# A change to a kernel

A Trainium2 kernel in raw Bass. Each change is traced through the code before it is run; then its result is given, and at the end why.

## The inputs

From the reference program:

~~~python
kernel_name = 'mk_adaln_ffn_d1_seqx_r8_f2ea4c'
~~~

The reference program's inputs, by name, type and shape:

~~~text
x: float32 [32, 32, 256]
itok_B_0_6: int32 [32]
L0_cond_W: float32 [256, 256]
L0_cond_A: float32 [8, 16, 256]
L0_cond_Bm: float32 [8, 256, 16]
L0_cond_scalings: float32 [8]
L0_ffn_w_gate: float32 [8, 256]
L0_ffn_w1: float32 [8, 704, 256]
L0_ffn_w2: float32 [8, 256, 704]
L0_ffn_w3: float32 [8, 704, 256]
~~~

## The kernel

This version passes the check below. Parts that the changes do not touch are left out, as marked.

~~~python
from contextlib import ExitStack
import concourse.bass as bass
from concourse import mybir
P = 128
TOKENS = 1024
DIM = 256
KC = DIM // P
HALF = 512
HALVES = TOKENS // HALF
BATCH, SEQ = 32, 32
ADAPTERS, RANK = 8, 16
EXPERTS = 8
HIDDEN = 704
FULL = HIDDEN // P
TAIL = HIDDEN - FULL * P
TILES = TOKENS // P
PAIRS = EXPERTS // 2
TOP = 2
IN_HALF = TILES // HALVES
ITEM_COLS = 2 * KC * P
TAILS_AT = FULL * ITEM_COLS
DOWN_AT = TAILS_AT + KC * 2 * TAIL
W_COLS = DOWN_AT + FULL * DIM
STACK_AT = W_COLS
HI_COLS = W_COLS + DIM
SLOT_COLS = HI_COLS + W_COLS
RING = 4
RING_SHIFT = 2
PIECES = [slice(0, 2 * ITEM_COLS), slice(2 * ITEM_COLS, DOWN_AT), slice(DOWN_AT, W_COLS)]
HI_PIECES = [PIECES[0], PIECES[1], slice(DOWN_AT, HI_COLS)]
RAW_LOADS = [16, 16, 48]
PK_A = 0
PK_W = PK_A + KC * P
PK_B = PK_W + KC * DIM
PK_G = PK_B + DIM
PK_S = PK_G + KC * EXPERTS
PK_COLS = PK_S + 1
SLOTS = (TOP * TOKENS + EXPERTS * (P - 1)) // P
STEPS = 3
ITEMS = SLOTS * STEPS
WIDTH = [4 * P, 4 * P, 3 * P]
UNITS = [2 * P, 2 * P, P + TAIL]
CHOICES = TOP * TILES
SELECTED = 1
GU_BANKS = 4
HBUFS = 3
WARM_UP = 11
DIRECT = 2
SENT = SLOTS - DIRECT
PER_WORD = 6
WORDS = (SLOTS + 1) // PER_WORD
BITS = 4
LATE_SLOTS = (1,)
CLEAR = SLOTS - HI_COLS // DIM
FETCHED = {2: (CLEAR, 10), 3: (10, 14), 4: (14, 18), 5: (18, 20), 6: (20, 21), 7: (21, SLOTS)}
SHARED_AT = {8: 2, 13: 3}
PACE = 44
SHARES_AT = ITEMS - 22
SHARE_PARTS = 6
SHARES_BEHIND = 12
STAGED = 1
STAGED_LOW = 3
Q_IN = 128.0
LUT_MIN = -128.0
EXP_POLY = [1.2659316303564871e-11, 9.735014572243017e-09, 6.169693278934574e-06,
            0.0031588352285325527, 1.2130615711212158, 310.5437927246094, 39749.59375]
KEY_OFFSET = 8.0 * (1 - LUT_MIN / 2)
ROUND_SIGNED = 1.5 * 2.0 ** 23
ROUND_POSITIVE = 2.0 ** 23
ALU = mybir.AluOpType
ACT = mybir.ActivationFunctionType
# ... lines 72 to 77 left out
AX_X = mybir.AxisListType.X
def moe_kernel(nc, x_dram, pack_dram, idx_dram, w_dram, wtail_dram, comb_dram, out_dram):
    c_dram = nc.dram_tensor("cond_rows", (TOKENS, DIM), F32, kind="Internal").ap()
    y_dram = nc.dram_tensor("expert_rows", (TOP * TOKENS + SLOTS * P, DIM), F32, kind="Internal").ap()
    share_dram = nc.dram_tensor("shares", (P * TOP * TILES, 1), F32, kind="Internal").ap()
    with ExitStack() as ctx:
        def sb(name, shape, dt=F32):
            return ctx.enter_context(nc.sbuf_tensor(name, shape, dt))
        def ps(name):
            return ctx.enter_context(nc.psum_tensor(name, [P, HALF], F32))
        def sem(name):
            return ctx.enter_context(nc.semaphore(name))
        zeros = sb("zeros", [P, P], F32R)
        ident = sb("ident", [P, P])
        before = sb("before", [P, P], F16)
# ... lines 93 to 97 left out
        slot_no = sb("slot_no", [1, SLOTS + 1, EXPERTS])
# ... lines 99 to 105 left out
        masked = sb("masked", [P, TOP, TILES * EXPERTS])
        filled = sb("filled", [P, EXPERTS])
        based = sb("based", [P, EXPERTS, EXPERTS])
        base_of = sb("base_of", [P, EXPERTS])
        first_pos = sb("first_pos", [P, TILES])
        ends = sb("ends", [P, EXPERTS])
        ends_i = sb("ends_i", [P, EXPERTS], I32)
        at_slot = sb("at_slot", [1, SLOTS + 1, EXPERTS])
        slot_f = sb("slot_f", [1, SLOTS + 1])
        slot_w = sb("slot_w", [1, SLOTS + 1])
        words_f = sb("words_f", [1, WORDS])
        words = sb("words", [1, WORDS], I32)
        digits = sb("digits", [1, SLOTS + 1])
# ... lines 119 to 141 left out
        xs_hi = [sb(f"xs_hi{i}", [P, KC * P], F32R) for i in range(2)]
        xs_lo = [sb(f"xs_lo{i}", [P, KC * P], F32R) for i in range(2)]
# ... lines 144 to 150 left out
        with ExitStack() as early:
            def sb_early(name, shape, dt=F32):
                return early.enter_context(nc.sbuf_tensor(name, shape, dt))
# ... lines 154 to 167 left out
        with ExitStack() as under:
            at_low = ((STAGED_LOW + RING_SHIFT) % RING) * SLOT_COLS + HI_COLS
            under.enter_context(nc.sbuf_tensor("under_raw_low", [P, at_low], F32))
            raw_low = under.enter_context(nc.sbuf_tensor("raw_low", [P, W_COLS], F32))
# ... lines 172 to 185 left out
        ya = ps("ya")
        xt = ps("xt")
# ... lines 188 to 212 left out
        c_out = sem("c_out")
        c_stored = sem("c_stored")
        dve_step = sem("dve_step")
        picked_ready = sem("picked_ready")
        ranks_done = sem("ranks_done")
        hot_ready = sem("hot_ready")
        picks_ready = sem("picks_ready")
        src_done = sem("src_done")
        src_ready = sem("src_ready")
        dst_ready = sem("dst_ready")
        slots_ready = sem("slots_ready")
        rows_in = [sem(f"rows_in{s}") for s in range(SLOTS)]
        whi_ready = sem("whi_ready")
        stage_in = [sem(f"stage_in{k}") for k in range(len(PIECES))]
        raw_low_in = [sem(f"raw_low_in{k}") for k in range(len(PIECES))]
        raw_free = [sem(f"raw_free{k}") for k in range(len(PIECES) - 1)]
        second_ready = sem("second_ready")
# ... lines 230 to 233 left out
        xt_done = sem("xt_done")
        xs_hi_ready = sem("xs_hi_ready")
        xs_lo_ready = sem("xs_lo_ready")
# ... lines 237 to 259 left out
        def tok_of(h):
            return slice(h * HALF, (h + 1) * HALF)
        def as_f32(ap):
            return ap.bitcast(F32)
        def ring_at(e):
            return ((e + RING_SHIFT) % RING) * SLOT_COLS
        def hi_part(e, cols):
            return w_all[:, ring_at(e) + cols.start:ring_at(e) + cols.stop]
        def lo_part(e, cols):
            return w_all[:, ring_at(e) + HI_COLS + cols.start:ring_at(e) + HI_COLS + cols.stop]
        def stack_part(e, part):
            return w_all[part, ring_at(e) + STACK_AT:ring_at(e) + STACK_AT + DIM]
        def from_raw(e):
            return stage if e == STAGED else raw_low if e == STAGED_LOW else raw
        def raw_tail(e, part=slice(0, P)):
            return raw_low_tail[part, :] if e == STAGED_LOW else from_raw(e)[part, W_COLS:HI_COLS]
        def landed_of(e):
            return stage_in if e == STAGED else raw_low_in if e == STAGED_LOW else raw_in
        def in_raw_before(e):
            return 0 if e == STAGED + 1 else STAGED_LOW - 1 if e == STAGED_LOW + 1 else e - 1
        def turn_of(e):
            return 0 if e in (STAGED, STAGED_LOW) else e - (e > STAGED) - (e > STAGED_LOW)
        def turned_at(s):
            return 2 if s + 1 in LATE_SLOTS else 1
        LOW_HALF = slice(0, TAIL)
        def step_of(i):
            return i // STEPS, i % STEPS
        c_bank = [gu[t // 2][:, (t % 2) * DIM:(t % 2 + 1) * DIM] for t in range(TILES)]
        g_at = ya[:, 256:256 + (KC + 1) * EXPERTS]
        logits_at = [ya[:, :], xt[:, :]]
        turned_logits = ht[0][:, 0:2 * TILES * EXPERTS]
# ... lines 291 to 294 left out
        def _(sp):
            for kc in range(KC):
                sp.dma_start(x[:, kc, 0:HALF], x_dram[:, kc, 0:HALF]).then_inc(x_in[kc], 16)
            sp.dma_start(x[:, :, HALF:], x_dram[:, :, HALF:]).then_inc(x_in[2], 16)
            def raw_weights(e):
                landed = landed_of(e)
                for k, cols in enumerate(PIECES):
                    if turn_of(e) and k < 2:
                        sp.wait_ge(raw_free[k], turn_of(e))
                    elif turn_of(e):
                        sp.wait_ge(w_ready, in_raw_before(e) + 1)
                    if e == STAGED + 1 and k == 1:
                        sp.wait_ge(rows_in[1], 16)
                    sp.dma_start(from_raw(e)[:, cols], w_dram[e, :, cols]).then_inc(landed[k], 16)
                for half in range(2):
                    sp.dma_start(raw_tail(e, slice(half * TAIL, (half + 1) * TAIL)),
                                 wtail_dram[e // 2, (e % 2) * TAIL:(e % 2 + 1) * TAIL, :]).then_inc(landed[2], 16)
            raw_weights(0)
            raw_weights(1)
            raw_weights(2)
            sp.wait_ge(xt_done, 1)
            raw_weights(STAGED_LOW)
            sp.wait_ge(zeros_ready, 1)
            sp.wait_ge(w_ready, STAGED + 1)
            sp.dma_start(y_dram[0:TOP * TOKENS, :].rearrange("(p r) (h d) -> p (r h) d", p=P, h=KC),
                         as_f32(zeros[:, :]).unsqueeze(1).broadcast_to(
                             [P, TOP * TILES * KC, P])).then_inc(rows_zeroed, 16)
            for e in range(4, EXPERTS):
                raw_weights(e)
            sp.wait_ge(w_ready, EXPERTS)
            sp.dma_start(x_back, x_dram[:, :, :]).then_inc(x_back_in, 16)
            sp.wait_ge(scattered, 16 * SENT)
            back = y_dram[0:TOP * TOKENS, :].rearrange("(k h p t) d -> k h p t d", k=TOP, h=HALVES, p=P)
            for h in range(HALVES):
                for k in range(TOP):
                    sp.dma_start(y_back[:, k, h * IN_HALF:(h + 1) * IN_HALF, :], back[k, h]).then_inc(y_in[h], 16)
            for b in range(KC * HALVES):
                sp.wait_ge(out_ready, b + 1)
                h, c = b // KC, b % KC
                sp.dma_start(out_dram[:, c, tok_of(h)], out_sb[:, c, tok_of(h)]).then_inc(out_stored, 16)
            sp.wait_ge(out_stored, 16 * KC * HALVES)
        @block.gpsimd
        def _(pool):
            nc.gpsimd.memset(as_f32(zeros[:, :]), 0.0).then_inc(zeros_ready, 1)
            nc.gpsimd.memset(as_f32(g_both[:, :, :]), 0.0).then_inc(zeros_ready, 1)
            nc.gpsimd.memset(ident[:, :], 0.0).then_inc(pool_step, 1)
            nc.gpsimd.memset(before[:, :], 1.0).then_inc(pool_step, 1)
            nc.gpsimd.memset(lower[:, :, :], float(P)).then_inc(pool_step, 1)
            nc.gpsimd.iota(adapter_i[:, :], [[0, 1]], base=0, channel_multiplier=1)
            pool.wait_ge(pool_step, 3)
            nc.gpsimd.affine_select(out=ident[:, :], in_=ident[:, :], compare_op=ALU.not_equal, fill=1.0, base=0,
                                    pattern=[[-1, P]], channel_multiplier=1).then_inc(consts_ready, 1)
# ... lines 347 to 364 left out
                           allow_small_or_imprecise_dtypes=True)
            for i in range(PER_WORD):
                nc.gpsimd.memset(digits[:, :].rearrange("p (w i) -> p w i", i=PER_WORD)[:, :, i:i + 1],
                                 float(1 << (BITS * i)))
            nc.gpsimd.iota(slot_no[:, :, :], [[1, SLOTS + 1], [0, EXPERTS]], base=0, channel_multiplier=0,
                           allow_small_or_imprecise_dtypes=True).then_inc(consts_ready, 1)
            def gather(s):
                nc.gpsimd.indirect_dma_start(
                    out=rows[:, s, :], out_offset=None, in_=c_dram[:, :],
                    in_offset=bass.IndirectOffsetOnAxis(ap=src_i[:, s:s + 1], axis=0)).then_inc(rows_in[s], 16)
            def low(e, k):
                cols = PIECES[k]
                return nc.gpsimd.tensor_tensor(lo_part(e, cols), from_raw(e)[:, cols], as_f32(hi_part(e, cols)),
                                               ALU.subtract)
            def tail_low(e):
                stack = stack_part(e, LOW_HALF)
                return nc.gpsimd.tensor_tensor(stack, raw_tail(e, LOW_HALF), as_f32(stack), ALU.subtract)
            pool.wait_ge(src_ready, 1)
            pool.wait_ge(c_stored, 16 * (TILES // 2))
            for s in range(1, CLEAR):
                gather(s)
            def scatter(s):
                pool.wait_ge(dst_ready, 1)
                pool.wait_ge(rows_zeroed, 16)
                pool.wait_ge(y_out, s + 1)
                nc.gpsimd.indirect_dma_start(
                    out=y_dram[:, :], out_offset=bass.IndirectOffsetOnAxis(ap=dst_i[:, s:s + 1], axis=0),
                    in_=rows[:, s, :], in_offset=None).then_inc(scattered, 16)
            def fetch(e, n):
                if FETCHED[e][0] + n < FETCHED[e][1]:
                    gather(FETCHED[e][0] + n)
            pool.wait_ge(w_ready, 2)
            for e in (2, 3):
                for k in range(len(PIECES) - 1):
                    pool.wait_ge(whi_ready, len(PIECES) * e + k + 1)
                    ins = low(e, k)
                    if from_raw(e) is raw:
                        ins.then_inc(raw_free[k], 1)
                    fetch(e, k)
                for n in range(2, 4):
                    fetch(e, n)
                pool.wait_ge(whi_ready, len(PIECES) * (e + 1))
                pool.wait_ge(third_ready, e - 1)
                tail_low(e).then_inc(w_ready, 1)
            steps = 0
            for e in range(RING, EXPERTS):
                pool.wait_ge(slots_ready, 1)
                last = nc.gpsimd.value_load(ends_i[0:1, e - RING:e - RING + 1], min_val=1, max_val=SLOTS)
                pool.wait_ge(down_done, last * STEPS)
                pool.sem_inc(ring_free, 1)
                pool.wait_ge(ring_free, e - RING + 1)
                def high(k):
                    pool.wait_ge(raw_in[k], RAW_LOADS[k] * (turn_of(e) + 1))
                    nc.gpsimd.tensor_copy(hi_part(e, HI_PIECES[k]), raw[:, HI_PIECES[k]]).then_inc(whi_step, 1)
# ... lines 419 to 449 left out
        def _(act):
# ... lines 451 to 454 left out
            def copy(out, in_):
                return nc.scalar.activation(out, in_, ACT.Copy)
            def expert_hi(e, k):
                act.wait_ge(landed_of(e)[k], RAW_LOADS[k] * (turn_of(e) + 1))
                if k == 2 and e == STAGED_LOW:
                    copy(hi_part(e, PIECES[k]), from_raw(e)[:, PIECES[k]])
                    copy(stack_part(e, slice(0, P)), raw_tail(e)).then_inc(whi_ready, 1)
                else:
                    copy(hi_part(e, HI_PIECES[k]), from_raw(e)[:, HI_PIECES[k]]).then_inc(whi_ready, 1)
            def c_copy(b):
                act.wait_ge(c_done, b + 1)
                copy(c_rows[:, 2 * b:2 * b + 2, :].rearrange("p t d -> p (t d)"), gu[b][:, :]).then_inc(c_out, 1)
                act.wait_ge(c_out, b + 1)
                h, at = 2 * b // IN_HALF, 2 * b % IN_HALF
                act.dma_start(c_dram.rearrange("(h p t) d -> p h t d", h=HALVES, p=P)[:, h, at:at + 2, :],
                              c_rows[:, 2 * b:2 * b + 2, :]).then_inc(c_stored, 16)
            act.wait_ge(pack_a_in, 16)
            copy(pk_hi[:, 0:PK_W], pack[:, 0:PK_W]).then_inc(pk_hi_ready, 1)
            for kc in range(KC):
                act.wait_ge(x_in[kc], 16)
                copy(x_hi[:, kc, 0:HALF], x[:, kc, 0:HALF]).then_inc(x_hi_ready, 1)
            act.wait_ge(x_in[2], 16)
            copy(x_hi[:, :, HALF:], x[:, :, HALF:]).then_inc(x_hi_ready, 1)
            act.wait_ge(turned, 1)
            copy(w_t[:, :, :, :].rearrange("p a b c -> p (a b c)"), xt[:, :]).then_inc(turned_out, 1)
            act.wait_ge(turned, 2)
            copy(b_t[:, :, :].rearrange("p a b -> p (a b)"), gu[3][:, 0:DIM]).then_inc(turned_out, 1)
            act.wait_ge(xa_masked, 1)
            copy(xa_hi[0][:, :], xa[0][:, :]).then_inc(xa_hi_ready, 1)
            expert_hi(0, 0)
            act.wait_ge(g_done, 1)
            act.wait_ge(zeros_ready, 2)
            copy(g_both[:, :, 0:EXPERTS], g_at.rearrange("p (c e) -> p c e", e=EXPERTS)).then_inc(g_hi_ready, 1)
            act.wait_ge(xa_masked, 2)
            copy(xa_hi[1][:, :], xa[1][:, :]).then_inc(xa_hi_ready, 1)
            act.wait_ge(pack_in, 16)
            copy(pk_hi[:, PK_W:], pack[:, PK_W:PK_G]).then_inc(pk_hi_ready, 1)
            for h in range(HALVES):
                act.wait_ge(logits_made, h + 1)
                copy(logits[:, tok_of(h)], logits_at[h]).then_inc(logits_out, 1)
            expert_hi(0, 1)
            c_copy(0)
            c_copy(1)
            expert_hi(0, 2)
            expert_hi(1, 0)
            c_copy(2)
            c_copy(3)
            expert_hi(1, 1)
            expert_hi(1, 2)
            def silu(i):
                s, j = step_of(i)
                act.wait_ge(gu_done, i + 1)
                bank = gu[i % GU_BANKS]
                if j < 2:
                    nc.scalar.activation(sg[i % 2][:, :].rearrange("p (a b) -> p a b", b=P),
                                         bank[:, :].rearrange("p (a k b) -> p a k b", k=2, b=P)[:, :, 0, :],
                                         ACT.Silu).then_inc(silu_done, 1)
                else:
                    nc.scalar.activation(sg[i % 2][:, 0:P], bank[:, 0:P], ACT.Silu)
                    nc.scalar.activation(sg[i % 2][:, P:P + TAIL], bank[:, 2 * P:2 * P + TAIL],
                                         ACT.Silu).then_inc(silu_done, 1)
            def slot_hi(s):
                act.wait_ge(xt_done, s + 1)
                copy(xs_hi[s % 2][:, :], xt[:, 0:DIM]).then_inc(xs_hi_ready, 1)
            def hidden_hi(i):
                act.wait_ge(ht_done, i + 1)
                copy(h_hi[i % HBUFS][:, :], ht[i % 2][:, 0:2 * P]).then_inc(h_hi_ready, 1)
            def scale_first(b):
                act.wait_ge(y_in[2 * b // IN_HALF], 16 * TOP)
                for t in (2 * b, 2 * b + 1):
                    nc.scalar.activation(y_back[:, 0, t, :], y_back[:, 0, t, :], ACT.Copy,
                                         scale=weight[:, t:t + 1]).then_inc(y1_scaled, 1)
            def direct_hi(s):
                act.wait_ge(down_done, STEPS * (s + 1))
                act.wait_ge(share_in, 16 * DIRECT)
                nc.scalar.activation(y_hi[:, s - SENT, :], ya[:, 0:DIM], ACT.Copy,
                                     scale=share[:, s - SENT:s - SENT + 1]).then_inc(y_hi_ready, 1)
            slot_hi(0)
            for i in range(ITEMS + 1):
                s, j = step_of(i)
                if i < ITEMS:
                    silu(i)
                if j == turned_at(s) and s + 1 < SLOTS:
                    slot_hi(s + 1)
# ... lines 539 to 545 left out
                if 6 <= i < 9:
                    if i == 7:
                        act.wait_ge(c_stored, 16 * (TILES // 2))
                    expert_hi(3, i - 6)
                if i == SHARES_AT + SHARE_PARTS:
                    act.wait_ge(weight_ready, 1)
                    for k in range(TOP):
                        act.dma_start(share_dram[k * TOKENS:(k + 1) * TOKENS, :].rearrange(
# ... lines 554 to 562 left out
        def _(dve):
            steps = [0]
            def chain(ins):
                steps[0] += 1
                ins.then_inc(dve_step, 1)
                dve.wait_ge(dve_step, steps[0])
            def beside(ins):
                steps[0] += 1
                ins.then_inc(dve_step, 1)
            def pk_lo_part(cols, count):
                dve.wait_ge(pk_hi_ready, count)
                nc.vector.tensor_tensor(pk_lo[:, cols], pack[:, cols], as_f32(pk_hi[:, cols]),
                                        ALU.subtract).then_inc(pk_lo_ready, 1)
            def x_lo_part(kc, tok, count):
                dve.wait_ge(x_hi_ready, count)
                nc.vector.tensor_tensor(x_lo[:, kc, tok], x[:, kc, tok], as_f32(x_hi[:, kc, tok]),
                                        ALU.subtract).then_inc(x_lo_ready, 1)
            nb = HALF // SEQ
            def mask_part(h):
                dve.wait_ge(xa_done, h + 1)
                nc.vector.tensor_tensor(
                    xa[h][:, :].rearrange("p (b s) -> p b s", s=SEQ),
                    ht[h][:, :].rearrange("p (b s) -> p b s", s=SEQ),
                    adapter_mask[:, h * nb:(h + 1) * nb].unsqueeze(2).broadcast_to([P, nb, SEQ]),
                    ALU.mult).then_inc(xa_masked, 1)
            def xa_lo_part(h):
                dve.wait_ge(xa_hi_ready, h + 1)
                nc.vector.tensor_tensor(xa_lo[h][:, :], xa[h][:, :], as_f32(xa_hi[h][:, :]),
                                        ALU.subtract).then_inc(xa_lo_ready, 1)
            def first_lo(half):
                cols = slice(half * ITEM_COLS, (half + 1) * ITEM_COLS)
                dve.wait_ge(whi_ready, 1)
                return nc.vector.tensor_tensor(lo_part(0, cols), raw[:, cols], as_f32(hi_part(0, cols)), ALU.subtract)
# ... lines 596 to 617 left out
            def full(i):
                return rt[:, i, :]
            def by_tile(ap):
                return ap.rearrange("p (t e) -> p t e", e=EXPERTS)
            def spread(i):
                return rs[:, i, :].unsqueeze(2).broadcast_to([P, TILES, EXPERTS])
            z, key, other, poly, extra = range(5)
            most, key_1, key_2, total = range(4)
            dve.wait_ge(logits_done, 1)
            chain(nc.vector.tensor_reduce(
                by_tile(full(z)),
# ... lines 629 to 632 left out
            chain(nc.vector.tensor_scalar(full(z), full(z), LUT_MIN, -LUT_MIN / 2, ALU.max, ALU.add))
            dve.wait_ge(consts_ready, 2)
            chain(nc.vector.scalar_tensor_tensor(full(key), full(z), float(EXPERTS), tie[:, :], ALU.mult, ALU.add))
            chain(nc.vector.tensor_reduce(rs[:, key_1, :], by_tile(full(key)), AX_X, ALU.max))
# ... lines 637 to 642 left out
            chain(nc.vector.tensor_tensor(by_tile(mask[:, 1, :]), by_tile(full(key)), spread(key_2), ALU.is_equal))
            dve.wait_ge(ranks_done, 1)
            chain(nc.vector.scalar_tensor_tensor(first_pos[:, :], by_tile(ranks[:, 0:rank_cols])[:, :, 0], 1.0,
                                                 picked[:, 0:TILES, 0], ALU.add, ALU.mult))
            nc.vector.tensor_tensor(picks, row_no[:, :].unsqueeze(1).broadcast_to([P, TILES, P]),
                                    first_pos[:, :].unsqueeze(2).broadcast_to([P, TILES, P]),
                                    ALU.is_equal).then_inc(picks_ready, 1)
            chain(nc.vector.tensor_scalar(filled[:, :], ranks[:, rank_cols:rank_cols + EXPERTS], 1.0 / P,
                                          (P - 1.0) / (2 * P), ALU.mult, ALU.add))
            chain(nc.vector.tensor_scalar(filled[:, :], filled[:, :], ROUND_POSITIVE, ROUND_POSITIVE,
                                          ALU.add, ALU.subtract))
            chain(nc.vector.scalar_tensor_tensor(
                based[:, :, :], filled[:, :].unsqueeze(1).broadcast_to([P, EXPERTS, EXPERTS]), 1.0,
                lower[:, :, :], ALU.max, ALU.mult))
            chain(nc.vector.tensor_reduce(base_of[:, :], based[:, :, :], AX_X, ALU.add))
            chain(nc.vector.tensor_tensor(by_tile(full(other)), by_tile(ranks[:, 0:rank_cols]),
                                          base_of[:, :].unsqueeze(1).broadcast_to([P, TILES, EXPERTS]), ALU.add))
            chain(nc.vector.tensor_tensor(masked[:, :, :], mask[:, :, :],
                                          full(other).unsqueeze(1).broadcast_to([P, TOP, TILES * EXPERTS]), ALU.mult))
            with nc.allow_low_precision(reason="positions are whole numbers below 2944"):
                chain(nc.vector.tensor_reduce(pos[:, :],
# ... lines 664 to 669 left out
                                           ALU.is_equal))
            chain(nc.vector.tensor_tensor(hot_r[:, :, :], iota_r[:, :, :],
                                          row_of[:, :].unsqueeze(1).broadcast_to([P, P, CHOICES]), ALU.is_equal))
            nc.vector.tensor_tensor(tok_s[:, :, :], hot_s[:, :, :],
                                    token_id[:, :].unsqueeze(1).broadcast_to([P, SLOTS + 1, CHOICES]),
                                    ALU.mult).then_inc(hot_ready, 1)
            beside(nc.vector.scalar_tensor_tensor(ends[:, :], filled[:, :], 1.0, filled[:, :], ALU.max, ALU.max))
            dve.wait_ge(dve_step, steps[0])
            chain(nc.vector.scalar_tensor_tensor(ends[:, :], base_of[:, :], 1.0 / P, ends[:, :], ALU.mult, ALU.add))
            beside(nc.vector.tensor_copy(ends_i[:, :], ends[:, :]))
            chain(nc.vector.tensor_tensor(at_slot[:, :, :],
                                          ends[0:1, :].unsqueeze(1).broadcast_to([1, SLOTS + 1, EXPERTS]),
                                          slot_no[:, :, :], ALU.is_le))
            chain(nc.vector.tensor_reduce(slot_f[:, :], at_slot[:, :, :], AX_X, ALU.add))
            chain(nc.vector.tensor_scalar(slot_f[:, :], slot_f[:, :], 1.0, float(EXPERTS), ALU.add, ALU.min))
            chain(nc.vector.tensor_tensor(slot_w[:, :], slot_f[:, :], digits[:, :], ALU.mult))
            chain(nc.vector.tensor_reduce(words_f[:, :], slot_w[:, :].rearrange("p (w i) -> p w i", i=PER_WORD),
                                          AX_X, ALU.add))
            nc.vector.tensor_copy(words[:, :], words_f[:, :]).then_inc(slots_ready, 1)
            def tokens_of_rows():
                dve.wait_ge(src_done, 1)
                chain(nc.vector.tensor_copy(code[:, :], ht[1][:, 0:SLOTS + 1]))
                chain(nc.vector.tensor_scalar(second[:, :], code[:, :], TOKENS + 0.5, float(TOKENS),
                                              ALU.is_gt, ALU.mult))
                chain(nc.vector.scalar_tensor_tensor(token[:, :], code[:, :], 1.0, second[:, :],
                                                     ALU.max, ALU.subtract))
                nc.vector.tensor_scalar(src_i[:, :], token[:, :], 1.0, None, ALU.subtract).then_inc(src_ready, 1)
            def destinations():
                chain(nc.vector.scalar_tensor_tensor(spare[:, :], code[:, :], 0.0, spare_row[:, :],
                                                     ALU.is_equal, ALU.mult))
                nc.vector.scalar_tensor_tensor(dst_i[:, :], code[:, :], 1.0, spare[:, :],
                                               ALU.subtract, ALU.add).then_inc(dst_ready, 1)
                last = slice(SENT, SLOTS)
                beside(nc.vector.scalar_tensor_tensor(place[:, :], code[:, last], 1.0, second[:, last],
                                                      ALU.subtract, ALU.subtract))
                nc.vector.tensor_scalar(share_at[:, :], code[:, last], 1.0, 1.0,
                                        ALU.max, ALU.subtract).then_inc(share_at_ready, 1)
            def expert_lo(e, k):
                cols = PIECES[k]
                dve.wait_ge(whi_ready, len(PIECES) * e + k + 1)
                return nc.vector.tensor_tensor(lo_part(e, cols), from_raw(e)[:, cols], as_f32(hi_part(e, cols)),
                                               ALU.subtract)
            parts = [slice(0, 512), slice(512, 1024), slice(1024, 1536), slice(1536, 2048), slice(2048, DOWN_AT)]
            def second_lo(n):
                dve.wait_ge(whi_ready, len(PIECES) * STAGED + (1 if n < 2 else 2))
                return nc.vector.tensor_tensor(lo_part(STAGED, parts[n]), stage[:, parts[n]],
                                               as_f32(hi_part(STAGED, parts[n])), ALU.subtract)
            def expert_tail_lo(e):
                stack = stack_part(e, LOW_HALF)
                return nc.vector.tensor_tensor(stack, raw_tail(e, LOW_HALF), as_f32(stack), ALU.subtract)
            def slot_lo(s):
                dve.wait_ge(xs_hi_ready, s + 1)
                nc.vector.tensor_tensor(xs_lo[s % 2][:, :], xt[:, 0:DIM],
                                        as_f32(xs_hi[s % 2][:, :]), ALU.subtract).then_inc(xs_lo_ready, 1)
            def hidden(i):
                s, j = step_of(i)
                dve.wait_ge(silu_done, i + 1)
                bank = gu[i % GU_BANKS]
                if j < 2:
                    nc.vector.tensor_tensor(hid[i % HBUFS][:, :].rearrange("p (a b) -> p a b", b=P),
                                            bank[:, :].rearrange("p (a k b) -> p a k b", k=2, b=P)[:, :, 1, :],
                                            sg[i % 2][:, :].rearrange("p (a b) -> p a b", b=P),
                                            ALU.mult).then_inc(hid_done, 1)
                else:
                    nc.vector.tensor_tensor(hid[i % HBUFS][:, 0:P], bank[:, P:2 * P], sg[i % 2][:, 0:P], ALU.mult)
                    nc.vector.tensor_tensor(
                        hid[i % HBUFS][:, P:2 * P].rearrange("p (a b) -> p a b", b=TAIL),
                        bank[:, 2 * P + TAIL:3 * P].unsqueeze(1).broadcast_to([P, 2, TAIL]),
                        sg[i % 2][:, P:P + TAIL].unsqueeze(1).broadcast_to([P, 2, TAIL]),
                        ALU.mult).then_inc(hid_done, 1)
            def hidden_lo(i):
                dve.wait_ge(h_hi_ready, i + 1)
                nc.vector.tensor_tensor(h_lo[i % HBUFS][:, :], ht[i % 2][:, 0:2 * P], as_f32(h_hi[i % HBUFS][:, :]),
                                        ALU.subtract).then_inc(h_lo_ready, 1)
            def slot_out(s):
                if s < SENT:
                    dve.wait_ge(down_done, STEPS * (s + 1))
                    nc.vector.tensor_copy(rows[:, s, :], ya[:, 0:DIM]).then_inc(y_out, 1)
                else:
                    dve.wait_ge(y_hi_ready, s - SENT + 1)
                    nc.vector.scalar_tensor_tensor(y_lo[:, s - SENT, :], ya[:, 0:DIM],
                                                   share[:, s - SENT:s - SENT + 1], as_f32(y_hi[:, s - SENT, :]),
                                                   ALU.mult, ALU.subtract).then_inc(y_out, 1)
            def mix(b):
                for t in (2 * b, 2 * b + 1):
                    dve.wait_ge(y1_scaled, t + 1)
                    nc.vector.scalar_tensor_tensor(y_back[:, 1, t, :], y_back[:, 1, t, :],
                                                   weight[:, TILES + t:TILES + t + 1], y_back[:, 0, t, :],
                                                   ALU.mult, ALU.add).then_inc(mixed, 1)
            def weights_of_choices(part):
                by_choice = weight[:, :].rearrange("p (k t) -> p k t", t=TILES)
# ... lines 761 to 786 left out
                if part == 5:
                    chain(nc.vector.reciprocal(rs[:, total, :], weight_sum[:, :]))
                    nc.vector.tensor_tensor(by_choice, by_choice,
                                            rs[:, total, :].unsqueeze(1).broadcast_to([P, TOP, TILES]),
                                            ALU.mult).then_inc(weight_ready, 1)
            expert_lo(0, 1).then_inc(raw_free[1], 1)
            expert_lo(0, 2)
            slot_lo(0)
            tokens_of_rows()
            expert_tail_lo(0).then_inc(w_ready, 1)
            second_lo(0)
            for i in range(ITEMS + 2):
                s, j = step_of(i)
                if i < ITEMS:
                    hidden(i)
                if i == 0:
# ... lines 803 to 805 left out
                if i == ITEMS:
                    dve.wait_ge(weight_ready, 1)
                    mix(0)
                    mix(1)
# ... lines 810 to 828 left out
            mix(3)
            dve.wait_ge(x_back_in, 16)
            for b in range(KC * HALVES):
                h, c = b // KC, b % KC
                dve.wait_ge(joined, b + 1)
                nc.vector.tensor_tensor(out_sb[:, c, tok_of(h)], gu[b][:, :], x_back[:, c, tok_of(h)],
                                        ALU.add).then_inc(out_ready, 1)
        @block.tensor
        def _(pe):
# ... lines 838 to 841 left out
            def small(at, width, kc_step, kc):
                cols = slice(at + kc * kc_step, at + kc * kc_step + width)
                return pk_hi[:, cols], pk_lo[:, cols]
            def adapters_hi(h):
                tok = tok_of(h)
                for kc in range(KC):
                    w_h, w_l = small(PK_A, P, P, kc)
                    pe.wait_ge(x_hi_ready, kc + 1 if h == 0 else KC + 1)
                    if h == kc == 0:
                        pe.wait_ge(pk_hi_ready, 1)
                    nc.tensor.matmul(ht[h][:, :], w_h, x_hi[:, kc, tok], start=kc == 0, stop=False)
                    if h == kc == 0:
                        pe.wait_ge(pk_lo_ready, 1)
                    nc.tensor.matmul(ht[h][:, :], w_l, x_hi[:, kc, tok], start=False, stop=False)
            def adapters_lo(h):
                tok = tok_of(h)
                for kc in range(KC):
                    pe.wait_ge(x_lo_ready, kc + 1 if h == 0 else KC + 1)
                    last = nc.tensor.matmul(ht[h][:, :], small(PK_A, P, P, kc)[0], x_lo[:, kc, tok],
                                            start=False, stop=kc == KC - 1)
                last.then_inc(xa_done, 1)
# ... lines 863 to 875 left out
            def router_of_x():
                pe.wait_ge(turned_out, 2)
                for c in range(KC + 1):
                    for oc in range(KC):
                        w_c = w_t[:, oc, c, :] if c < KC else b_t[:, oc, :]
                        last = nc.tensor.matmul(g_at[:, c * EXPERTS:(c + 1) * EXPERTS], w_c,
                                                pack[:, PK_G + oc * EXPERTS:PK_G + (oc + 1) * EXPERTS],
                                                start=oc == 0, stop=oc == KC - 1, skip_group_check=True)
                last.then_inc(g_done, 1)
            def base(t):
                tok = slice(t * P, (t + 1) * P)
                for kc in range(KC):
                    w_h, w_l = small(PK_W, DIM, DIM, kc)
                    for n, (v, w) in enumerate(((x_hi, w_h), (x_hi, w_l), (x_lo, w_h))):
                        nc.tensor.matmul(c_bank[t], v[:, kc, tok], w, start=t % 2 == 0 and kc == n == 0, stop=False,
                                         skip_group_check=True)
            def low_rank(t):
                h, at = t // (TILES // HALVES), t % (TILES // HALVES)
                tok = slice(at * P, (at + 1) * P)
                w_h, w_l = small(PK_B, DIM, 0, 0)
                nc.tensor.matmul(c_bank[t], xa_hi[h][:, tok], w_h, start=False, stop=False, skip_group_check=True)
                nc.tensor.matmul(c_bank[t], xa_hi[h][:, tok], w_l, start=False, stop=False, skip_group_check=True)
                return nc.tensor.matmul(c_bank[t], xa_lo[h][:, tok], w_h, start=False, stop=t % 2 == 1,
                                        skip_group_check=True)
            def logits_of_x(h):
                for kc in range(KC):
                    for n, v in enumerate((x_hi, x_lo)):
                        nc.tensor.matmul(logits_at[h], g_both[:, kc, :], v[:, kc, tok_of(h)],
                                         start=kc == n == 0, stop=False)
            def logits_of_xa(h):
                nc.tensor.matmul(logits_at[h], g_both[:, KC, :], xa_hi[h][:, :], start=False, stop=False)
                return nc.tensor.matmul(logits_at[h], g_both[:, KC, :], xa_lo[h][:, :], start=False, stop=True)
            def turn_logits(h):
                pe.wait_ge(logits_out, h + 1)
                for t in range(h * TILES // HALVES, (h + 1) * TILES // HALVES):
                    last = nc.tensor.transpose(turned_logits[:, 2 * EXPERTS * t:2 * EXPERTS * (t + 1)],
                                               logits[0:2 * EXPERTS, t * P:(t + 1) * P],
                                               ident[0:2 * EXPERTS, 0:2 * EXPERTS])
                return last
# ... lines 915 to 928 left out
            def conditioned(b):
                for t in (2 * b, 2 * b + 1):
                    base(t)
                for t in (2 * b, 2 * b + 1):
                    last = low_rank(t)
                last.then_inc(c_done, 1)
# ... lines 935 to 946 left out
            last.then_inc(ranks_done, 1)
            base(3)
            low_rank(2)
            low_rank(3).then_inc(c_done, 1)
            conditioned(2)
            conditioned(3)
            pe.wait_ge(picks_ready, 1)
            for kc in range(KC):
                for t in range(TILES):
                    pe.wait_ge(c_out, t // 2 + 1)
                    last = nc.tensor.matmul(xt[:, kc * P:(kc + 1) * P], c_rows[:, t, kc * P:(kc + 1) * P],
                                            picks[:, t, :], start=t == 0, stop=t == TILES - 1)
            last.then_inc(xt_done, 1)
            pe.wait_ge(hot_ready, 1)
            for j in range(CHOICES):
                last = nc.tensor.matmul(ht[1][:, 0:SLOTS + 1], hot_r[:, :, j], tok_s[:, :, j],
                                        start=j == 0, stop=j == CHOICES - 1)
            last.then_inc(src_done, 1)
            def turn_slot(s):
                pe.wait_ge(rows_in[s], 16)
                for kc in range(KC):
                    last = nc.tensor.transpose(xt[:, kc * P:(kc + 1) * P], rows[:, s, kc * P:(kc + 1) * P], ident[:, :])
                last.then_inc(xt_done, 1)
            def moving(at, offset, count):
                cols = w_all[:, bass.ds(at + offset, count * 2 * P)]
                return cols.rearrange("p (a b) -> p a b", b=2 * P)[:, :, 0:P]
            def gate_up(i, at):
                s, j = step_of(i)
                if j == 0:
                    pe.wait_ge(xs_hi_ready, s + 1)
                if i < GU_BANKS:
                    pe.wait_ge(c_out, i + 1)
                out = gu[i % GU_BANKS][:, 0:WIDTH[j]]
                n = WIDTH[j] // P
                first = j * 2 * ITEM_COLS
                stay_hi, stay_lo = xs_hi[s % 2], xs_lo[s % 2]
                for kc in range(KC):
                    for part in (HI_COLS, 0):
                        nc.tensor.matmul(out, stay_hi[:, kc * P:(kc + 1) * P], moving(at, part + first + kc * P, n),
                                         start=kc == 0 and part == HI_COLS, stop=False)
                if j == 1 and (s == 0 or (s + 1) % PER_WORD == 0) and s + 1 < SLOTS:
                    word[(s + 1) // PER_WORD] = load_word((s + 1) // PER_WORD)
                if j == 2 and s + 1 < SLOTS:
                    at_of[s + 1] = slot_code(s + 1)
                if j == 0:
                    pe.wait_ge(xs_lo_ready, s + 1)
                for kc in range(KC):
                    last = nc.tensor.matmul(out, stay_lo[:, kc * P:(kc + 1) * P], moving(at, first + kc * P, n),
                                            start=False, stop=kc == KC - 1)
                last.then_inc(gu_done, 1)
            def turn_hidden(i):
                pe.wait_ge(hid_done, i + 1)
                for q in range(2):
                    last = nc.tensor.transpose(ht[i % 2][:, q * P:(q + 1) * P], hid[i % HBUFS][:, q * P:(q + 1) * P],
                                               ident[:, :])
                last.then_inc(ht_done, 1)
# ... lines 1003 to 1023 left out
            def load_word(w):
                if w == 0:
                    pe.wait_ge(slots_ready, 1)
                return nc.tensor.value_load(words[0:1, w:w + 1], min_val=0, max_val=(1 << (BITS * PER_WORD)) - 1)
            def slot_code(s):
                code = pe.snap((word[s // PER_WORD] >> (BITS * (s % PER_WORD))) & ((1 << BITS) - 1))
                return code, pe.snap(((code + (RING_SHIFT - 1)) & (RING - 1)) * SLOT_COLS)
            def join_part(b, l, part, first=False, last=False):
                h, c = b // KC, b % KC
                return nc.tensor.matmul(gu[b][:, :], part[:, l, c * P:(c + 1) * P], hot_out[:, l, tok_of(h)],
                                        start=first, stop=last, skip_group_check=True)
            def join(b, l, first=False):
                join_part(b, l, y_hi, first=first)
                join_part(b, l, y_lo)
            def turn_sent(t):
                pe.wait_ge(mixed, t + 1)
                for c in range(KC):
                    b = t // (TILES // HALVES) * KC + c
                    at = t % (TILES // HALVES) * P
                    last = nc.tensor.matmul(gu[b][:, at:at + P], y_back[:, 1, t, c * P:(c + 1) * P], ident[:, :],
                                            is_transpose=True, start=False, stop=False, skip_group_check=True)
                    if t == TILES - 1:
                        last.then_inc(joined, 1)
# ... lines 1047 to 1088 left out
def kernel(**inputs):
# ... lines 1090 to 1092 left out
    def chunked(a):
        return a.reshape(KC, P, *a.shape[1:]).swapaxes(0, 1)
# ... lines 1095 to 1120 left out
    args = [nc.dram_tensor(k, v.shape, mybir.dt.from_np(v.dtype), kind="ExternalInput").ap()
            for k, v in arrays.items()]
    comb_dram = nc.dram_tensor("combine_t", (EXPERTS, TOKENS), F32, kind="Internal").ap()
    out = nc.dram_tensor("out_t", (P, KC, TOKENS), F32, kind="ExternalOutput").ap()
# ... lines 1125 to 1128 left out
~~~

## The check

Each version is built for the chip and then run in the instruction-level simulator with its race detector on. The run must end, and the outputs must be finite and agree with the reference within bounds. A version can fail by a data race, a semaphore race, a deadlock, NaN or inf, wrong values, a read of memory that it has not written, or a refusal by the build. The simulator fills memory that was never written with NaN and refuses most reads of bytes that still belong to an earlier tile.

## Change 1, to the kernel above

~~~diff
--- before.py
+++ after.py
@@ -109,6 +109,7 @@
         base_of = sb("base_of", [P, EXPERTS])
         first_pos = sb("first_pos", [P, TILES])
         ends = sb("ends", [P, EXPERTS])
+        ended = sb("ended", [P, EXPERTS])
         ends_i = sb("ends_i", [P, EXPERTS], I32)
         at_slot = sb("at_slot", [1, SLOTS + 1, EXPERTS])
         slot_f = sb("slot_f", [1, SLOTS + 1])
@@ -220,6 +221,8 @@
         src_done = sem("src_done")
         src_ready = sem("src_ready")
         dst_ready = sem("dst_ready")
+        bases_ready = sem("bases_ready")
+        word_step = sem("word_step")
         slots_ready = sem("slots_ready")
         rows_in = [sem(f"rows_in{s}") for s in range(SLOTS)]
         whi_ready = sem("whi_ready")
@@ -281,6 +284,8 @@
             return 0 if e in (STAGED, STAGED_LOW) else e - (e > STAGED) - (e > STAGED_LOW)
         def turned_at(s):
             return 2 if s + 1 in LATE_SLOTS else 1
+        def halves_of(s):
+            return KC + s
         LOW_HALF = slice(0, TAIL)
         def step_of(i):
             return i // STEPS, i % STEPS
@@ -312,7 +317,7 @@
             raw_weights(0)
             raw_weights(1)
             raw_weights(2)
-            sp.wait_ge(xt_done, 1)
+            sp.wait_ge(xt_done, halves_of(0))
             raw_weights(STAGED_LOW)
             sp.wait_ge(zeros_ready, 1)
             sp.wait_ge(w_ready, STAGED + 1)
@@ -368,6 +373,30 @@
                                  float(1 << (BITS * i)))
             nc.gpsimd.iota(slot_no[:, :, :], [[1, SLOTS + 1], [0, EXPERTS]], base=0, channel_multiplier=0,
                            allow_small_or_imprecise_dtypes=True).then_inc(consts_ready, 1)
+            words_made = [0]
+            def then(ins):
+                words_made[0] += 1
+                ins.then_inc(word_step, 1)
+                pool.wait_ge(word_step, words_made[0])
+            pool.wait_ge(bases_ready, 1)
+            then(nc.gpsimd.tensor_scalar(ends[:, :], filled[:, :], 1.0, None, ALU.max))
+            then(nc.gpsimd.tensor_scalar(ended[:, :], base_of[:, :], 1.0 / P, None, ALU.mult))
+            then(nc.gpsimd.tensor_tensor(ends[:, :], ends[:, :], ended[:, :], ALU.add))
+            then(nc.gpsimd.tensor_copy(ends_i[:, :], ends[:, :]))
+            then(nc.gpsimd.tensor_tensor(at_slot[:, :, :], slot_no[:, :, :],
+                                         ends[0:1, :].unsqueeze(1).broadcast_to([1, SLOTS + 1, EXPERTS]),
+                                         ALU.subtract))
+            then(nc.gpsimd.tensor_scalar(at_slot[:, :, :], at_slot[:, :, :], 0.0, None, ALU.is_ge))
+            then(nc.gpsimd.tensor_tensor(at_slot[:, :, 0:4], at_slot[:, :, 0:4], at_slot[:, :, 4:8], ALU.add))
+            then(nc.gpsimd.tensor_tensor(at_slot[:, :, 0:2], at_slot[:, :, 0:2], at_slot[:, :, 2:4], ALU.add))
+            then(nc.gpsimd.tensor_tensor(slot_f[:, :], at_slot[:, :, 0], at_slot[:, :, 1], ALU.add))
+            then(nc.gpsimd.tensor_scalar(slot_f[:, :], slot_f[:, :], 1.0, float(EXPERTS), ALU.add, ALU.min))
+            then(nc.gpsimd.tensor_tensor(slot_w[:, :], slot_f[:, :], digits[:, :], ALU.mult))
+            by_word = slot_w[:, :].rearrange("p (w i) -> p w i", i=PER_WORD)
+            then(nc.gpsimd.tensor_tensor(by_word[:, :, 0:3], by_word[:, :, 0:3], by_word[:, :, 3:6], ALU.add))
+            then(nc.gpsimd.tensor_tensor(words_f[:, :], by_word[:, :, 0], by_word[:, :, 1], ALU.add))
+            then(nc.gpsimd.tensor_tensor(words_f[:, :], words_f[:, :], by_word[:, :, 2], ALU.add))
+            nc.gpsimd.tensor_copy(words[:, :], words_f[:, :]).then_inc(slots_ready, 1)
             def gather(s):
                 nc.gpsimd.indirect_dma_start(
                     out=rows[:, s, :], out_offset=None, in_=c_dram[:, :],
@@ -500,7 +529,6 @@
             c_copy(2)
             c_copy(3)
             expert_hi(1, 1)
-            expert_hi(1, 2)
             def silu(i):
                 s, j = step_of(i)
                 act.wait_ge(gu_done, i + 1)
@@ -514,8 +542,12 @@
                     nc.scalar.activation(sg[i % 2][:, P:P + TAIL], bank[:, 2 * P:2 * P + TAIL],
                                          ACT.Silu).then_inc(silu_done, 1)
             def slot_hi(s):
-                act.wait_ge(xt_done, s + 1)
+                act.wait_ge(xt_done, halves_of(s))
                 copy(xs_hi[s % 2][:, :], xt[:, 0:DIM]).then_inc(xs_hi_ready, 1)
+            def first_hi(kc):
+                act.wait_ge(xt_done, kc + 1)
+                cols = slice(kc * P, (kc + 1) * P)
+                copy(xs_hi[0][:, cols], xt[:, cols]).then_inc(xs_hi_ready, 1)
             def hidden_hi(i):
                 act.wait_ge(ht_done, i + 1)
                 copy(h_hi[i % HBUFS][:, :], ht[i % 2][:, 0:2 * P]).then_inc(h_hi_ready, 1)
@@ -529,7 +561,9 @@
                 act.wait_ge(share_in, 16 * DIRECT)
                 nc.scalar.activation(y_hi[:, s - SENT, :], ya[:, 0:DIM], ACT.Copy,
                                      scale=share[:, s - SENT:s - SENT + 1]).then_inc(y_hi_ready, 1)
-            slot_hi(0)
+            first_hi(0)
+            expert_hi(1, 2)
+            first_hi(1)
             for i in range(ITEMS + 1):
                 s, j = step_of(i)
                 if i < ITEMS:
@@ -654,7 +688,8 @@
             chain(nc.vector.scalar_tensor_tensor(
                 based[:, :, :], filled[:, :].unsqueeze(1).broadcast_to([P, EXPERTS, EXPERTS]), 1.0,
                 lower[:, :, :], ALU.max, ALU.mult))
-            chain(nc.vector.tensor_reduce(base_of[:, :], based[:, :, :], AX_X, ALU.add))
+            nc.vector.tensor_reduce(base_of[:, :], based[:, :, :], AX_X, ALU.add).then_inc(bases_ready, 1)
+            dve.wait_ge(bases_ready, 1)
             chain(nc.vector.tensor_tensor(by_tile(full(other)), by_tile(ranks[:, 0:rank_cols]),
                                           base_of[:, :].unsqueeze(1).broadcast_to([P, TILES, EXPERTS]), ALU.add))
             chain(nc.vector.tensor_tensor(masked[:, :, :], mask[:, :, :],
@@ -673,19 +708,6 @@
             nc.vector.tensor_tensor(tok_s[:, :, :], hot_s[:, :, :],
                                     token_id[:, :].unsqueeze(1).broadcast_to([P, SLOTS + 1, CHOICES]),
                                     ALU.mult).then_inc(hot_ready, 1)
-            beside(nc.vector.scalar_tensor_tensor(ends[:, :], filled[:, :], 1.0, filled[:, :], ALU.max, ALU.max))
-            dve.wait_ge(dve_step, steps[0])
-            chain(nc.vector.scalar_tensor_tensor(ends[:, :], base_of[:, :], 1.0 / P, ends[:, :], ALU.mult, ALU.add))
-            beside(nc.vector.tensor_copy(ends_i[:, :], ends[:, :]))
-            chain(nc.vector.tensor_tensor(at_slot[:, :, :],
-                                          ends[0:1, :].unsqueeze(1).broadcast_to([1, SLOTS + 1, EXPERTS]),
-                                          slot_no[:, :, :], ALU.is_le))
-            chain(nc.vector.tensor_reduce(slot_f[:, :], at_slot[:, :, :], AX_X, ALU.add))
-            chain(nc.vector.tensor_scalar(slot_f[:, :], slot_f[:, :], 1.0, float(EXPERTS), ALU.add, ALU.min))
-            chain(nc.vector.tensor_tensor(slot_w[:, :], slot_f[:, :], digits[:, :], ALU.mult))
-            chain(nc.vector.tensor_reduce(words_f[:, :], slot_w[:, :].rearrange("p (w i) -> p w i", i=PER_WORD),
-                                          AX_X, ALU.add))
-            nc.vector.tensor_copy(words[:, :], words_f[:, :]).then_inc(slots_ready, 1)
             def tokens_of_rows():
                 dve.wait_ge(src_done, 1)
                 chain(nc.vector.tensor_copy(code[:, :], ht[1][:, 0:SLOTS + 1]))
@@ -718,9 +740,14 @@
                 stack = stack_part(e, LOW_HALF)
                 return nc.vector.tensor_tensor(stack, raw_tail(e, LOW_HALF), as_f32(stack), ALU.subtract)
             def slot_lo(s):
-                dve.wait_ge(xs_hi_ready, s + 1)
+                dve.wait_ge(xs_hi_ready, halves_of(s))
                 nc.vector.tensor_tensor(xs_lo[s % 2][:, :], xt[:, 0:DIM],
                                         as_f32(xs_hi[s % 2][:, :]), ALU.subtract).then_inc(xs_lo_ready, 1)
+            def first_slot_lo(kc):
+                dve.wait_ge(xs_hi_ready, kc + 1)
+                cols = slice(kc * P, (kc + 1) * P)
+                nc.vector.tensor_tensor(xs_lo[0][:, cols], xt[:, cols], as_f32(xs_hi[0][:, cols]),
+                                        ALU.subtract).then_inc(xs_lo_ready, 1)
             def hidden(i):
                 s, j = step_of(i)
                 dve.wait_ge(silu_done, i + 1)
@@ -791,8 +818,9 @@
                                             ALU.mult).then_inc(weight_ready, 1)
             expert_lo(0, 1).then_inc(raw_free[1], 1)
             expert_lo(0, 2)
-            slot_lo(0)
+            first_slot_lo(0)
             tokens_of_rows()
+            first_slot_lo(1)
             expert_tail_lo(0).then_inc(w_ready, 1)
             second_lo(0)
             for i in range(ITEMS + 2):
@@ -950,18 +978,20 @@
             low_rank(3).then_inc(c_done, 1)
             conditioned(2)
             conditioned(3)
-            pe.wait_ge(picks_ready, 1)
-            for kc in range(KC):
+            def first_rows(kc):
                 for t in range(TILES):
                     pe.wait_ge(c_out, t // 2 + 1)
                     last = nc.tensor.matmul(xt[:, kc * P:(kc + 1) * P], c_rows[:, t, kc * P:(kc + 1) * P],
                                             picks[:, t, :], start=t == 0, stop=t == TILES - 1)
-            last.then_inc(xt_done, 1)
+                last.then_inc(xt_done, 1)
+            pe.wait_ge(picks_ready, 1)
+            first_rows(0)
             pe.wait_ge(hot_ready, 1)
             for j in range(CHOICES):
                 last = nc.tensor.matmul(ht[1][:, 0:SLOTS + 1], hot_r[:, :, j], tok_s[:, :, j],
                                         start=j == 0, stop=j == CHOICES - 1)
             last.then_inc(src_done, 1)
+            first_rows(1)
             def turn_slot(s):
                 pe.wait_ge(rows_in[s], 16)
                 for kc in range(KC):
@@ -972,8 +1002,8 @@
                 return cols.rearrange("p (a b) -> p a b", b=2 * P)[:, :, 0:P]
             def gate_up(i, at):
                 s, j = step_of(i)
-                if j == 0:
-                    pe.wait_ge(xs_hi_ready, s + 1)
+                if j == 0 and s:
+                    pe.wait_ge(xs_hi_ready, halves_of(s))
                 if i < GU_BANKS:
                     pe.wait_ge(c_out, i + 1)
                 out = gu[i % GU_BANKS][:, 0:WIDTH[j]]
@@ -981,6 +1011,8 @@
                 first = j * 2 * ITEM_COLS
                 stay_hi, stay_lo = xs_hi[s % 2], xs_lo[s % 2]
                 for kc in range(KC):
+                    if i == 0:
+                        pe.wait_ge(xs_hi_ready, kc + 1)
                     for part in (HI_COLS, 0):
                         nc.tensor.matmul(out, stay_hi[:, kc * P:(kc + 1) * P], moving(at, part + first + kc * P, n),
                                          start=kc == 0 and part == HI_COLS, stop=False)
@@ -989,7 +1021,7 @@
                 if j == 2 and s + 1 < SLOTS:
                     at_of[s + 1] = slot_code(s + 1)
                 if j == 0:
-                    pe.wait_ge(xs_lo_ready, s + 1)
+                    pe.wait_ge(xs_lo_ready, halves_of(s))
                 for kc in range(KC):
                     last = nc.tensor.matmul(out, stay_lo[:, kc * P:(kc + 1) * P], moving(at, first + kc * P, n),
                                             start=False, stop=kc == KC - 1)
~~~

### Trace

1. The diff, hunk by hunk.
- Adds SBUF `ended` [P, 8], semaphores `bases_ready` and `word_step`, and `halves_of(s) = KC + s`.
- SP's wait before `raw_weights(STAGED_LOW)` becomes `xt_done >= halves_of(0)`.
- Pool gains a chain over `filled`, `base_of`, `ends`, `ended`, `ends_i`, `at_slot`, `slot_f`, `slot_w`, `words_f`, `words`. The DVE block that made `ends`, `ends_i`, `at_slot`, `slot_f`, `slot_w`, `words_f` and `words` goes.
- ACT: `expert_hi(1, 2)` moves between `first_hi(0)` and `first_hi(1)`, which replace `slot_hi(0)`. Later slots wait on `halves_of(s)`.
- DVE: `base_of` raises `bases_ready`. `slot_lo(0)` becomes `first_slot_lo(0)`, then `tokens_of_rows()`, then `first_slot_lo(1)`.
- PE: the slot 0 row matmuls split into `first_rows(0)`, the 16 `hot_r` matmuls into `ht[1]`, and `first_rows(1)`. Both halves are in PSUM tensor `xt`.
- `gate_up` takes the new counts.

2. Do the new counts agree? KC = 256/128 = 2. PE raises `xt_done` to 1 and 2 in the two halves, then once per `turn_slot(s)`: slot 1 gives 3, slot 22 gives 24. `halves_of` gives 2, 3 and 24 for slots 0, 1 and 22. `xs_hi_ready` and `xs_lo_ready` each rise twice for slot 0 and once per later slot, so slot 1 waits for 3 and slot 22 for 24. `gate_up(0)` waits for 1 before kc 0 and 2 before kc 1, then for `xs_lo_ready` 2. The printed counts agree. Each semaphore has one incrementing engine, so no wait can be met by a different engine's increment.

3. Does the Pool chain read written bytes? `filled` is finished by `chain` calls on DVE before `based`. `base_of` raises `bases_ready` on its own completion, and Pool waits for 1. `ended` is written in full before the add that reads it. `digits` and `slot_no` come from Pool itself, on partition 0. Several completed `then` steps stand between writer and reader. Each later operation waits on the previous `word_step` value. All operands are SBUF, which GpSimd may use.

4. Are the values the same? The old test was `ends <= slot_no`; the new one is `slot_no - ends >= 0`. Eight flags fold as 0:4 plus 4:8, 0:2 plus 2:4, then columns 0 and 1. SLOTS = (2048 + 1016)//128 = 23, so 24 codes make 4 words of 6 digits. Digits fold 0+3, 1+4, 2+5, then all three. Each code is at most 8, so a word stays below 2^24 and is exact in fp32. `ends` is max(filled, 1) + base_of/128, as before. The arithmetic closes.

5. Are waits lost with the removed DVE block? `steps[0]` is counted by the calls that remain, so `dve_step` stays consistent. `tokens_of_rows` waits on `src_done`, which follows `hot_ready`. Pool's own `value_load` of `ends_i` follows `slots_ready`, which its last operation raises after the `ends_i` step. PE's first `load_word` waits on the same semaphore. The new DVE wait on `bases_ready` replaces the chain wait for `base_of`.

6. Can the new order hang? `first_rows(0)` needs `picks_ready` and `c_out` 4. ACT raises `c_out` 4 in `c_copy(3)`, ahead of `first_hi(0)`. `hot_ready` comes from DVE before it reaches `first_slot_lo(0)`. `first_rows(1)` needs no further ACT or DVE event. ACT's `expert_hi(1, 2)` needs only loads SP issued before its `xt_done` wait. Pool waits for `bases_ready` before gathers, and DVE reaches it after `ranks_done`, which needs no gather in the printed lines. No cycle appears. `whi_ready` still rises in the same order.

7. What does PE touch between the two halves? `ps` makes each tensor [P, 512] fp32, 2 KiB per partition, so `xt` is exactly one bank. `first_rows(0)` writes columns 0:128 and raises `xt_done` to 1. That permits ACT's `copy(xs_hi[0][:, cols], xt[:, cols])` on columns 0:128, on all 128 partitions. DVE's `first_slot_lo(0)` then reads the same columns after `xs_hi_ready` 1. PE goes on to `first_rows(1)`, writing columns 128:256 of `xt`.

8. Is anything between those readers and that writer? `first_rows(1)` waits only on `c_out`, already at 4 from `first_rows(0)`. Before it stand `hot_ready` and 16 matmuls into `ht[1]`, whose wait is met by DVE ahead of `first_slot_lo(0)`. PE does not wait on `xs_hi_ready` or `xs_lo_ready` until `gate_up(0)`, after `first_rows(1)`. Nothing therefore orders ACT's or DVE's first read with PE's second set of writes.

9. Do disjoint columns close it? The Trainium skill's PSUM page states that two different engines on one bank and one 32-partition quadrant collide even at disjoint columns, and that the hardware does not arbitrate. Both accesses cover all four quadrants. In the old order one increment followed all writes to `xt`, so readers started after PE had left the bank. That separation is gone.

10. Could `first_rows(1)` damage columns 0:128 otherwise? Its `start` at t = 0 clears written bits over the bank but not data, and half 0 has ended accumulation, so the values stand. Timing can also overlap: ACT passes `expert_hi(1, 1)` first, while PE runs 16 narrow matmuls and then eight matmuls of width 128. The overlap depends on the schedule; the missing order does not.

11. Remaining places: `ended` adds 32 bytes per partition and two semaphores are added; the totals cannot be formed from the printed lines. `down` and parts of the PE loop are left out and carry no weight here.

12. Forecast: counts, integer arithmetic and Pool data order hold. The leading fault is the unordered sharing of bank `xt` by `first_hi(0)` and `first_slot_lo(0)` against `first_rows(1)`. A detector that works by bank should report it as a PSUM conflict; one that compares only bytes would let it through, which leaves some chance of a pass.

Verdict before the run: it fails with a data race (chance of passing: 32 in 100).

### Result

The version failed with a data race.

~~~text
PsumBankConflict: PSUM bank conflict (core 0): Activation READ(xt) and the earlier PE WRITE(xt) both use PSUM bank 7, partitions 0-31, and nothing orders them: the earlier instruction is PE instruction #163 and engine Activation is only synchronized with PE instructions through #144.
Prior Instruction I-1763 :  PE Matmult wait:S[c_out]>=2 out=[dt.float32@xt_set+128:[[512, 128], [1, 128]]] in=[dt.float32@logits_set+256:[[1024, 128], [1, 128]], dt.float32@c_rows_set+640:[[2048, 128], [1, 128]]] start_tensor_calc=False stop_tensor_calc=False tile_size=(128, 128) tile_position=(0, 0) 
Current Instruction I-608 : ACT Activation wait:S[xt_done]>=1 out=[dt.float32r@xs_hi0_set:[[256, 128], [1, 128]]] in=[dt.float32@xt_set:[[512, 128], [1, 128]], 0, 1, 0] func=ActivationFunctionType.Copy  update:S[xs_hi_ready]++1
~~~

## Trying a fix

Steps 7 to 9 found it: the PE write at `xt_set+128`, instruction #163, is `first_rows(1)`; the Activation read is `first_hi(0)`, ordered only through #144. One wait on `xs_lo_ready` before `first_rows(1)` covers both readers, since `first_slot_lo(0)` follows `xs_hi_ready` 1.

~~~diff
--- before.py
+++ after.py
@@ -992,4 +992,5 @@
                                         start=j == 0, stop=j == CHOICES - 1)
             last.then_inc(src_done, 1)
+            pe.wait_ge(xs_lo_ready, 1)
             first_rows(1)
             def turn_slot(s):
~~~

PE now enters bank `xt` again only after ACT and DVE have read half 0. No cycle forms in the printed lines: `first_slot_lo(0)` needs neither `src_done` nor half 1, and `src_done` is raised before the wait. Counts and space stay unchanged. The split and Pool chain remain. The main risk is a second fault, in the Pool chain or left-out lines, that the first one hid. Chance of passing: 84 in 100.

The patched version passed the check.

The run confirms that one wait before `first_rows(1)` removes the conflict and that no further fault shows in this check; the patched version was not run on a chip. The patch cures the fault and keeps the split and the Pool chain. It gives up the overlap of the second half's matmuls with the reads of half 0. Another place to mend would be a different PSUM bank for one half; the printed code's `gu`, `ht`, `ya` and `xt` already account for all eight banks, so it would have to be a bank that is out of other use by then.

## Why change 1 failed

The rule that decides is that two engines must be kept apart by PSUM bank and 32-partition quadrant, even at disjoint columns. It comes from the message and from the PSUM page of the Trainium skill. Before the change, a single `xt_done` increment after both halves held the readers back. A chip would be harmed whenever the accesses overlap: the page gives `PSUM_COLLISION` and wrong reads. That overlap was not run.

The trace in hindsight. Steps 7 to 9 decided it, and they hold. The failing run settles step 12's doubt: the checker works by bank, not by bytes alone.

The trace left out a further pair in one bank: ACT's `first_hi(1)` against DVE's `first_slot_lo(0)`. In the failing version nothing printed orders these two reads. In the patched version PE waits for that DVE read before the second half, and `xt_done` 2 then releases ACT, so the same wait orders this pair too.

Step 11 left the space total and `down` open, and step 6 spoke of printed lines; the passing run shows no fault there under this check.

To carry over. When one completion increment over a PSUM tensor is split so that readers start earlier, check whether the producer's later writes, and the other readers, still touch the same bank and quadrant, even at other columns, with nothing to order them.
